# A change to a kernel

A Trainium2 kernel in raw Bass. Each change is traced through the code before it is run; then its result is given, and at the end why.

## The reference

~~~python
import numpy as np
import jax
import jax.numpy as jnp
def _softmax(x, axis=-1):
    return jax.nn.softmax(x, axis=axis)
def _gelu(x):
    return jax.nn.gelu(x, approximate=True)
def _silu(x):
    return jax.nn.silu(x)
def _sigmoid(x):
    return jax.nn.sigmoid(x)
def _layernorm(x, axis=-1, eps=1e-05):
    m = jnp.mean(x, axis=axis, keepdims=True)
    v = jnp.var(x, axis=axis, keepdims=True)
    return (x - m) / jnp.sqrt(v + eps)
def _scatter_add(tgt, idx, src, axis=0):
    return tgt.at[idx].add(src)
def _segment_sum(src, seg, n):
    return jax.ops.segment_sum(src, seg, n)
kernel_name = 'mk_macaron_d1_jaxref_r8_f149ac'
def setup_inputs(seed: int=0):
    np.random.seed(seed)
    _w = jnp.asarray
    def _L0_attn_setup():
        import jax, jax.numpy as jnp
        import numpy as np
        H = 512
        D = H // 4
        key = jax.random.key(seed)
        k1, k2, k3, k4, k5 = jax.random.split(key, 5)
        x = jax.random.normal(k1, (4, 512, H), dtype=jnp.float32)
        s_in = 1.0 / np.sqrt(H)
        Wqkv = jax.random.normal(k2, (H, 3 * D), dtype=jnp.float32) * s_in
        bqkv = jax.random.normal(k3, (3 * D,), dtype=jnp.float32) * 0.01
        Wo = jax.random.normal(k4, (D, H), dtype=jnp.float32) * (1.0 / np.sqrt(D))
        bo = jax.random.normal(k5, (H,), dtype=jnp.float32) * 0.01
        return {'x': x, 'Wqkv': Wqkv, 'bqkv': bqkv, 'Wo': Wo, 'bo': bo}
    _L0_attn_in = _L0_attn_setup()
    def _L0_ffn_setup():
        import jax, jax.numpy as jnp
        import numpy as np
        TOP_K = 2
        key = jax.random.key(seed)
        k0, k1, k2 = jax.random.split(key, 3)
        B, S, D, H, E = (4, 256, 512, 512, 8)
        sc = 1.0 / np.sqrt(D).astype(np.float32)
        x = jax.random.normal(k0, (B, S, D), dtype=jnp.float32)
        W_gate = jax.random.normal(k1, (D, E), dtype=jnp.float32) * sc
        b_gate = jnp.zeros((E,), dtype=jnp.float32)
        W_e = jax.random.normal(k2, (E, D, H), dtype=jnp.float32) * sc
        b_e = jnp.zeros((E, H), dtype=jnp.float32)
        return {'x': x, 'W_gate': W_gate, 'b_gate': b_gate, 'W_e': W_e, 'b_e': b_e}
    _L0_ffn_in = _L0_ffn_setup()
    _d = {'L0_attn_x': _L0_attn_in['x'], 'L0_attn_Wqkv': _L0_attn_in['Wqkv'], 'L0_attn_bqkv': _L0_attn_in['bqkv'], 'L0_attn_Wo': _L0_attn_in['Wo'], 'L0_attn_bo': _L0_attn_in['bo'], 'L0_ffn_W_gate': _L0_ffn_in['W_gate'], 'L0_ffn_b_gate': _L0_ffn_in['b_gate'], 'L0_ffn_W_e': _L0_ffn_in['W_e'], 'L0_ffn_b_e': _L0_ffn_in['b_e']}
    _x0 = _d['L0_attn_x']
    _d['L0_attn_x'] = jax.random.normal(jax.random.fold_in(jax.random.key(seed), 1), (4, 256, 512), dtype=_x0.dtype)
    del _x0
    return _d
def reference(L0_attn_x, L0_attn_Wqkv, L0_attn_bqkv, L0_attn_Wo, L0_attn_bo, L0_ffn_W_gate, L0_ffn_b_gate, L0_ffn_W_e, L0_ffn_b_e):
    def _L0_attn_ref(x, Wqkv, bqkv, Wo, bo):
        import jax, jax.numpy as jnp
        import numpy as np
        H = 512
        D = H // 4
        B, S, C = x.shape
        d = C // 4
        qkv = jnp.einsum('bsc,cf->bsf', x, Wqkv) + bqkv
        qkv = qkv.reshape(B, S, 3, d)
        q, k, v = (qkv[:, :, 0], qkv[:, :, 1], qkv[:, :, 2])
        scale = 1.0 / jnp.sqrt(jnp.float32(d)).astype(x.dtype)
        attn = jnp.einsum('bqd,bkd->bqk', q, k) * scale
        attn = jax.nn.softmax(attn, axis=-1)
        out = jnp.einsum('bqk,bkd->bqd', attn, v)
        return jnp.einsum('bqd,dc->bqc', out, Wo) + bo
    def _L0_ffn_ref(x, W_gate, b_gate, W_e, b_e):
        import jax, jax.numpy as jnp
        import numpy as np
        TOP_K = 2
        logits = x @ W_gate + b_gate
        _, top_idx = jax.lax.top_k(logits, TOP_K)
        y_all = jax.nn.relu(jnp.einsum('bsd,edh->bseh', x, W_e) + b_e)
        y = jnp.take_along_axis(y_all, top_idx[..., None], axis=2)
        return y.mean(axis=2)
    x = L0_attn_x
    x = x + 0.5 * _L0_ffn_ref(_layernorm(x, axis=-1), L0_ffn_W_gate, L0_ffn_b_gate, L0_ffn_W_e, L0_ffn_b_e)
    x = x + _L0_attn_ref(_layernorm(x, axis=-1), L0_attn_Wqkv, L0_attn_bqkv, L0_attn_Wo, L0_attn_bo)
    x = x + 0.5 * _L0_ffn_ref(_layernorm(x, axis=-1), L0_ffn_W_gate, L0_ffn_b_gate, L0_ffn_W_e, L0_ffn_b_e)
    return x
_drawn_inputs = setup_inputs
def setup_inputs(seed=0):
    import zlib
    import numpy as np
    out = dict(_drawn_inputs(seed))
    spreads = {'L0_ffn_b_gate': (0.0, 0.1), 'L0_ffn_b_e': (0.0, 0.1)}
    factors = {'L0_attn_bqkv': 2.964, 'L0_attn_bo': 4.171}
    for name, (base, spread) in spreads.items():
        noise = np.random.default_rng([zlib.crc32(name.encode()), seed]).standard_normal(out[name].shape)
        drawn = base * np.exp(spread * noise) if base else spread * noise
        out[name] = jnp.asarray(drawn.astype(out[name].dtype))
    for name, factor in factors.items():
        out[name] = (out[name] * factor).astype(out[name].dtype)
    return out
~~~

## The kernel

This version passes the check below. Parts that the changes do not touch are left out, as marked.

~~~python
from contextlib import ExitStack
import concourse.bass as bass
from concourse import mybir
P = 128
ALU = mybir.AluOpType
ACT = mybir.ActivationFunctionType
F32 = mybir.dt.float32
F32R = mybir.dt.float32r
BF16 = mybir.dt.bfloat16
I32 = mybir.dt.int32
U32 = mybir.dt.uint32
AX_X = mybir.AxisListType.X
EPS = 1e-5
TOP_K = 2
def macaron_kernel(nc, x_in, w_qkv, b_qkv, w_o, b_o, w_gate, b_gate, w_e, b_e, out):
    B, S, H = x_in.shape
    E, _, HO = w_e.shape
    D = w_o.shape[0]
    T = B * S
    NT = T // P
    NC = H // P
    TB = S // P
    J = NT * TOP_K
    JB = TB * TOP_K
    NS = T * TOP_K // P + E - 1
    WE = NC * H
    SCALE = float(D) ** -0.5
    HALF_MEAN = 0.5 / TOP_K
    NO_PAIR = 2 * TOP_K * T
    NY = (NS - 1, NS - 2)
    JA = (NT - TB) * TOP_K
    NA = -(-(JA * P - E * (P - 1)) // P)
    OUT = 64
    Q = P // NC
    assert S == 2 * P and D == P and HO == H and H == 512 and NT <= 8 and NT % 2 == 0
    assert T & (T - 1) == 0 and 3 < NA <= 6 and NS < OUT
    x_rows = x_in.rearrange("b s h -> (b s) h")
    out_rows = out.rearrange("b s h -> (b s) h")
    with ExitStack() as ctx:
        def sb(name, shape, dt=F32, at=ctx):
            return at.enter_context(nc.sbuf_tensor(name, shape, dt))
# ... lines 42 to 46 left out
        z_dram = [nc.dram_tensor(f"z_dram{f}", [TOP_K * T, H], F32, kind="Internal") for f in range(2)]
        XN = 4
        XG = 3
# ... lines 50 to 56 left out
        wlo = sb("wlo", [P, E * WE], F32R)
        be_bc = sb("be_bc", [P, E * H])
        with ExitStack() as late:
            xg_late = sb("xg_late", [P, XG, H], at=late)
# ... lines 61 to 67 left out
        bqk = sb("bqk", [P, 2])
        stats = sb("stats", [P, MR, 6])
        mv = sb("mv", [P, MR, 2])
        var_eps = sb("var_eps", [P, MR])
        rstd = sb("rstd", [P, MR])
        off = sb("off", [P, MR])
        neg_half = sb("neg_half", [P, TB])
# ... lines 75 to 81 stand in the diff
        ones = sb("ones", [P, P], BF16)
        iota_e = sb("iota_e", [P, E])
        iota_r = sb("iota_r", [P, P], BF16)
        iota_t = sb("iota_t", [P, NS])
        thresh = sb("thresh", [P, E, NT])
        part_id = sb("part_id", [P, 1])
        place_id = sb("place_id", [P, J])
        zeros_e = sb("zeros_e", [P, E])
        place_at = sb("place_at", [P, NT, TOP_K])
        incl = sb("incl", [P, E])
        bounds = sb("bounds", [P, 2, E])
        full = sb("full", [P, E])
        taken = sb("taken", [P, E])
        rank_f = sb("rank_f", [P, J])
        rank_u = sb("rank_u", [P, J], U32)
        slot_r = sb("slot_r", [P, J], U32)
# ... lines 98 to 112 stand in the diff
            with ExitStack() as part:
                xn_more = sb("xn_more", [P, NT - XN, H], at=part)
                ntile = sb("ntile", [P, E], at=part)
                excl = sb("excl", [P, E], at=part)
                start_t = sb("start_t", [P, J], at=part)
                slot_t = sb("slot_t", [P, J], at=part)
                place_lo = sb("place_lo", [P, NS], at=part)
                in_tile = sb("in_tile", [P, J, NS], at=part)
                mark = sb("mark", [P, 2, J, NS], BF16, at=part)
                above = sb("above", [P, E, NT], at=part)
                passed = sb("passed", [1, NS, E], at=part)
                row_hot = sb("row_hot", [P, J, P], BF16, at=part)
                picked = sb("picked", [P, NT, TOP_K, E], at=part)
# ... lines 126 to 131 stand in the diff
                v_ring = [sb(f"v{i}", [P, TB, D], at=part) for i in range(2)]
                prob = sb("prob", [P, TB, S], at=part)
                pt = sb("pt", [P, TB, S], at=part)
                ot = prob[:, 0, :]
                z_rows = sb("z_rows", [P, ZB, TOP_K, H], at=part)
            with ExitStack() as part:
                above_a = sb("above_a", [P, E, NT - 1], at=part)
                picked_a = sb("picked_a", [P, JA, 2, E], at=part)
                pair_a = sb("pair_a", [P, JA, 2], at=part)
                slot_a = sb("slot_a", [P, JA], at=part)
                out_a = sb("out_a", [P, JA], at=part)
                in_tile_a = sb("in_tile_a", [P, JA, NA], at=part)
                mark_a = sb("mark_a", [P, 2, JA, NA], BF16, at=part)
            with ExitStack() as part:
                xt_lo_late = sb("xt_lo_late", [P, 2, H], F32R, at=part)
                ypre_late = sb("ypre_late", [P, 2, H], at=part)
        with ExitStack() as shared:
            xg = sb("xg", [P, XG, H], at=shared)
# ... lines 150 to 167 left out
        def z_half(k, i, n):
            at = k * WE + i % 4 * H
            return (whi, wlo)[i // 4][:, at:at + n * H].bitcast(F32).rearrange("p (n h) -> p n h", h=H)
# ... lines 171 to 212 left out
        rank_read = sem("rank_read")
        in_tile_made = sem("in_tile_made")
        mark_made = sem("mark_made")
        row_made = sem("row_made")
# ... lines 217 to 221 left out
        gathered = [sem(f"gathered{s}") for s in range(XG)]
# ... lines 223 to 228 left out
        z_half_in = [[sem(f"z_half_loaded{k}_{i}") for i in range(NT // 2)] for k in range(TOP_K)]
        lower_added = sem("lower_added")
        z_first = [[sem(f"z_first{i}_{k}") for k in range(TOP_K)] for i in range(TB)]
# ... lines 232 to 251 left out
        norms = [u for b in range(B) for u in of("g0", b)] + of("att", 0) + of("att", 1)
        for b in range(B):
            tp_uses += (of("att", b + 1) if b + 1 < B else []) + (of("g1", b - 1) if b else [])
            norms += (of("g1", b - 1) if b else []) + (of("att", b + 2) if b + 2 < B else [])
        norms += of("g1", B - 1)
        tp_uses += [("exp1", 0)] + of("g1", B - 1) + [("exp1", t) for t in range(1, NS)]
        use_no = {u: n for n, u in enumerate(tp_uses)}
        norm_no = {u: n for n, u in enumerate(norms)}
# ... lines 260 to 266 left out
        def stores_from(s, upto):
            return sum(1 for n in range(upto) if xn_slot(n) == s and norms[n][0] != "att")
        LISTS = [(0, NS, J, g_ps), (0, NA, JA, v_ps), (NA, NS - NA, J, g_ps)]
        def marks(n):
            _, tiles, cols, _ = LISTS[n]
            if n == 1:
                return in_tile_a[:], mark_a[:]
            return in_tile[:, 0:cols, 0:tiles], mark[:, :, 0:cols, 0:tiles]
# ... lines 275 to 283 left out
        def split_lo(eng, n, done):
            eng.wait_ge(hi_made, n + 1)
            eng.tensor_tensor(half(wlo, n), half(raw, n), half(whi, n).bitcast(F32),
                              ALU.subtract).then_inc(done, 1)
        HEADS, STEP = (E, NA), 6
# ... lines 289 to 294 left out
        def _(sp):
# ... lines 296 to 300 left out
            def load_be(n):
                part = slice(n * E // 2, (n + 1) * E // 2)
                sp.dma_start(be_bc[:, n * E * H // 2:(n + 1) * E * H // 2],
                             b_e[part, :].rearrange("e h -> (e h)").partition_broadcast(P)
# ... lines 305 to 326 left out
            def wait_scatters(f, k):
                if k == 0:
                    sp.wait_ge(sent_made, f + 1)
                least = (T if k == 0 else T * TOP_K) // P // YB
# ... lines 331 to 334 left out
            def z_from(f, k):
                return z_dram[f].rearrange("(k t p) h -> k p t h", k=TOP_K, p=P)[k]
            for k in range(TOP_K):
# ... lines 338 to 340 left out
            for i in range(TB, NT):
                sp.wait_ge(x_ffn, i - ZB + 1)
                sp.dma_start(z_slot(i), z_dram[0].rearrange("(k t p) h -> t p k h", k=TOP_K, p=P)[i]
                             ).then_inc(z_in[i % ZB], 16)
            for k in range(TOP_K):
                wait_scatters(1, k)
                for i in range(0, NT, 2):
                    if k == 0 and i == NT // 2:
                        for s in range(XG):
                            sp.wait_ge(gathered[s], 16 * 2 * slot_uses(XG, s))
# ... lines 351 to 358 left out
        def _(pool):
# ... lines 360 to 370 left out
            pool.affine_select(out=before[:], in_=ones[:], compare_op=ALU.is_gt, fill=0.0, base=0,
# ... lines 372 to 384 left out
            pool.iota(place_id[:].rearrange("p (t k) -> p t k", k=TOP_K), pattern=[[P, NT], [0, TOP_K]],
# ... lines 386 to 389 left out
            for s in range(YB):
                pool.memset(sent_all[:].rearrange("p (k s) -> p k s", k=TOP_K)[:, :, s:s + 1],
# ... lines 392 to 403 left out
            def gather(f, t):
                if t >= XG:
                    pool.wait_ge(tp_full, use_no[(f"exp{f}", t - XG)] + 1)
                pool.indirect_dma_start(
                    out=xg_at(f, t % XG), out_offset=None, in_=xn_dram[f][0:T - S if f and t < NA else T, :],
                    in_offset=bass.IndirectOffsetOnAxis(ap=tok[:, t:t + 1], axis=0)
                ).then_inc(gathered[t % XG], 16)
            def scatter(f, t):
                pool.wait_ge(yrow_made, f * NS + t + 1)
                pool.indirect_dma_start(
                    out=z_dram[f][:, :], out_offset=bass.IndirectOffsetOnAxis(ap=place[:, t:t + 1], axis=0),
                    in_=yrow_at(f, t % YB), in_offset=None, bounds_check=TOP_K * T - 1, oob_is_err=False
                ).then_inc(scattered[t % YB], 16)
            def experts(f):
                def listed(n, upto):
                    pool.wait_ge(tok_made, n + 1)
                    for s in range(NT):
                        pool.wait_ge(xn_stored[s], 16 * stores_from(s, upto))
                if f:
                    pool.wait_ge(v_done, B)
                listed(f, norm_no[("g1", NT - TB)] if f else NT)
                for t in range(XG + 1):
# ... lines 426 to 434 stand in the diff
            def add_bo(b):
                pool.wait_ge(xn_made, norm_no[("att", min(TB * (b + 2), NT) - 1)] + 1)
                for i in range(TB * b, TB * (b + 1)):
                    pool.tensor_tensor(x[:, i, :], x[:, i, :], bo_bc[:], ALU.add).then_inc(bo_added, 1)
            for b in range(B):
                deviations("g0", b)
# ... lines 441 to 455 left out
        def _(act):
# ... lines 457 to 501 left out
            def experts(f):
                n0 = use_no[(f"exp{f}", 1)] - 1
                def hi_rows(t, full, done):
                    act.wait_ge(tp_full, full)
                    if done is not None:
# ... lines 507 to 509 left out
                def relu(t, made, sent):
                    if t < NY[f]:
                        act.wait_ge(ypre_made, made)
                    else:
                        act.wait_ge(exp_done, f * NS + t + 1)
                    if sent is not None:
                        act.wait_ge(scattered[t % YB], sent)
                    act.activation(yrow_at(f, t % YB), ypre_at(f, t % 2) if t < NY[f] else y_ps[t % 2][:], ACT.Relu,
# ... lines 518 to 520 left out
                def tile(t):
# ... lines 522 to 527 left out
                    relu(t, f * NY[0] + t + 1, sent(t) or None)
# ... lines 529 to 539 left out
                with act.Fori(first, LOOPS[f]) as r:
                    for j in range(STEP):
                        t = head + j
                        hi_rows(t + 1, r * STEP + (n0 + t + 2), r * STEP + (f * NS + t))
                        relu(t, r * STEP + (f * NY[0] + t + 1), r * (16 * STEP // YB) + sent(t))
# ... lines 545 to 553 left out
            def softmax(b):
# ... lines 555 to 558 left out
                for q in range(TB):
                    act.activation(prob[:, q, :], sp_ps[:, q * S:(q + 1) * S], ACT.Exp,
                                   bias=nmax[:, q:q + 1], scale=SCALE,
                                   accum_out=psumrow[:, q:q + 1]).then_inc(prob_made, 1)
# ... lines 563 to 620 left out
        def _(pe):
            def warm_up(n, bank=rk_ps):
                for _ in range(n):
                    pe.matmul(bank[:], ones[:], ones[:].unsqueeze(1).broadcast_to([P, 4, P]),
                              start=True, stop=True)
            def transpose_xn(kind, b):
                for i in range(TB * b, TB * (b + 1)):
# ... lines 628 to 634 left out
                    for c in range(NC):
                        last = pe.transpose(tp_ps[n % 2][:, c * P:(c + 1) * P],
                                            xn_at(m)[:, c * P:(c + 1) * P], ident[:])
                    last.then_inc(tp_full, 1)
            exp_uses = {n: int(kind[-1]) * NS + t for n, (kind, t) in enumerate(tp_uses) if kind[:3] == "exp"}
            def gate(f, b):
# ... lines 641 to 643 left out
                for c in range(NC):
                    last = pe.matmul(gate_ps[c * Q:(c + 1) * Q, :], wg[:, c, :], xt_gate[:, c, :],
                                     start=True, stop=True)
                last.then_inc(gate_done, 1)
            def transpose_logits(f, b):
                pe.wait_ge(gate_copied, f * B + b + 1)
                for i in range(TB):
                    last = pe.transpose(logit_ps[:, i, :, :].rearrange("p c q -> p (c q)"),
                                        logit_t[:, i * P:(i + 1) * P], ident[:])
# ... lines 653 to 659 stand in the diff
                if f and b == B - 1:
                    pe.wait_ge(rank_read, f * (B + 1) + b + 1)
                for i in range(TB * b, TB * (b + 1)):
                    for k in range(TOP_K):
                        pe.matmul(rank[:, i, :], before[:], onehot[:, i, k, :],
                                  start=(i == 0 and k == 0), stop=False, skip_group_check=True)
                        rest = onehot[:, i, k, :].unsqueeze(1).broadcast_to([P, NT - i, E])
                        last = pe.matmul(rank[:, i + 1:NT + 1, :], ones[:], rest,
                                         start=False, stop=(i == NT - 1 and k == TOP_K - 1),
                                         skip_group_check=True)
                last.then_inc(rank_done, 1)
            def token_list(n):
                _, tiles, cols, bank = LISTS[n]
                pe.wait_ge(mark_made, 2 * (n + 1))
                for j in range(cols):
                    if j % JB == 0:
                        pe.wait_ge(row_hot_made, ((n > 0) * J + j) // JB + 1)
                    last = pe.matmul(list_at(tiles, bank), row_hot[:, j, :], marks(n)[1][:, :, j, :],
                                     start=(j == 0), stop=(j == cols - 1))
                last.then_inc(list_done, 1)
                warm_up(WARM[n], sp_ps)
            def experts(f):
                n0 = use_no[(f"exp{f}", 1)] - 1
                def transposes(t, landed, free_sem, free):
                    pe.wait_ge(gathered[t % XG], landed)
                    pe.wait_ge(free_sem, free)
                    for c in range(NC):
# ... lines 687 to 693 stand in the diff
                        pe.wait_ge(ypre_made, read)
                    if f == 0 and t < E:
                        pe.wait_ge(hi_made, 2 * (t + 1))
                        pe.wait_ge(lo_made, 2 * (t + 1))
                    n = 0
                    if t >= NY[f]:
                        pe.matmul(y_ps[t % 2][:], ident[:], be_bc[:, bass.ds(e * H, H)], start=True, stop=False)
                        n = 1
                    hi, lo = xt_hi_at(f, t % 2), xt_lo_at(f, t % 2)
                    for rows, w in ((hi, whi), (hi, wlo), (lo, whi)):
                        if rows is lo:
# ... lines 705 to 710 stand in the diff
                                             start=(n == 0), stop=(rows is lo and c == NC - 1))
                            n += 1
                    last.then_inc(exp_done, 1)
                def landed(t):
                    return 16 * (f * slot_uses(XG, t % XG) + t // XG + 1)
                def next_transposes(t):
                    last = use_no[(f"exp{f}", t)] - 2
                    if t >= 2 and last in exp_uses:
                        transposes(t, landed(t), xt_made, exp_uses[last] + 1)
                    else:
                        transposes(t, landed(t), tp_copied, last + 1)
                def inside(t):
                    if f == 0 and t == 0:
# ... lines 724 to 740 stand in the diff
                    if f and t == 1:
                        count(1, B - 1)
                        next_transposes(2)
                next_transposes(0)
                if f == 0:
                    warm_up(3)
# ... lines 747 to 751 left out
                with pe.Fori(0, LOOPS[f]) as r:
                    for j in range(STEP):
                        t = HEADS[f] + j
                        transposes(t + 1, r * (16 * STEP // XG) + landed(t + 1), xt_made,
                                   r * STEP + (f * NS + t))
                        product(t, r * STEP + t, r * STEP + (n0 + t + 1), r * STEP + (f * NS + t + 1),
                                r * STEP + (f * NY[0] + t - 1))
                for t in range(REST[f], NS):
                    tile(t)
            def project_qk(b, first=0, end=2):
# ... lines 762 to 769 left out
                for j in range(first, end):
                    for c in range(NC):
                        last = pe.matmul(qk_ps[:, j * S:(j + 1) * S], wqkv[:, c, j * D:(j + 1) * D],
                                         xt_att[:, c, :], start=(c == 0), stop=(c == NC - 1))
                if end == 2:
                    last.then_inc(qk_done, 1)
            def project_v(b):
# ... lines 777 to 779 left out
                for i in range(TB):
                    for c in range(NC):
                        last = pe.matmul(v_ps[:, i * D:(i + 1) * D], xt_att[:, c, i * P:(i + 1) * P],
                                         wqkv[:, c, 2 * D:3 * D], start=(c == 0), stop=(c == NC - 1))
                last.then_inc(v_done, 1)
            def scores(b):
# ... lines 786 to 790 left out
                for q in range(TB):
                    last = pe.matmul(sp_ps[:, q * S:(q + 1) * S], qk[:, 0, q * P:(q + 1) * P],
                                     qk[:, 1, :], start=True, stop=True)
                last.then_inc(score_done, 1)
            def transpose_prob(b):
                pe.wait_ge(prob_made, TB * (b + 1))
                for k in range(TB):
                    for q in range(TB):
                        last = pe.transpose(sp_ps[:, k * S + q * P:k * S + (q + 1) * P],
                                            prob[:, q, k * P:(k + 1) * P], ident[:])
                last.then_inc(pt_done, 1)
            def mix_v(b):
                pe.wait_ge(pt_copied, b + 1)
                pe.wait_ge(v_made, b + 1)
                for k in range(TB):
                    last = pe.matmul(sp_ps[:, 0:S], v_ring[b % 2][:, k, :], pt[:, k, :],
                                     start=(k == 0), stop=(k == TB - 1))
                last.then_inc(ot_done, 1)
# ... lines 809 to 879 left out
        def _(dve):
            steps = [0]
            def step(ins):
                steps[0] += 1
                ins.then_inc(dve_step, 1)
                return steps[0]
            def link(ins):
                dve.wait_ge(dve_step, step(ins))
            def moments(kind, b):
                n = norm_no[(kind, TB * b)]
                s = n % MR
                read = []
                for i in range(TB):
# ... lines 893 to 897 left out
                    read.append(step(dve.bn_stats(stats[:, s + i, :], x[:, TB * b + i, :])))
                for i in range(TB):
                    dve.wait_ge(dve_step, read[i])
                    last = step(dve.bn_aggr(mv[:, s + i, :], stats[:, s + i, :]))
                dve.wait_ge(dve_step, last)
# ... lines 903 to 912 left out
            def normalise(kind, b):
                for i in range(TB * b, TB * (b + 1)):
                    n = norm_no[(kind, i)]
                    s = n % MR
                    if last_in_slot(n) is not None:
                        dve.wait_ge(tp_full, use_no[norms[last_in_slot(n)]] + 1)
# ... lines 919 to 923 left out
            def choose(f, b):
                m = f * B + b
                dve.wait_ge(logit_done, m + 1)
                dve.tensor_reduce(logit[:], logit_ps[:, :, :, 0:E].rearrange("p t c e -> p t e c"), AX_X, ALU.add
                                  ).then_inc(logit_read, 1)
                dve.wait_ge(logit_read, m + 1)
# ... lines 930 to 949 stand in the diff
            def pick_rank(f, b, n=1):
                tiles = slice(TB * b, TB * (b + n))
                dve.wait_ge(rank_done, f * B + b + n)
                dve.tensor_tensor(picked[:, tiles], onehot[:, tiles],
                                  rank[:, tiles, :].unsqueeze(2).broadcast_to([P, n * TB, TOP_K, E]),
                                  ALU.mult).then_inc(rank_read, n)
            def sum_rank(b, n=1):
                tiles = slice(TB * b, TB * (b + n))
                return dve.tensor_reduce(rank_f[:, pair_columns(b, n)],
                                         picked[:, tiles].rearrange("p t k e -> p (t k) e"), AX_X, ALU.add)
            def rank_to_int(b, n=1):
                return dve.tensor_copy(rank_u[:, pair_columns(b, n)], rank_f[:, pair_columns(b, n)])
            def rank_row(b, n=1):
                return dve.tensor_single_scalar(slot_r[:, pair_columns(b, n)], rank_u[:, pair_columns(b, n)],
                                                P - 1, ALU.bitwise_and)
            def rank_tile(b, n=1):
                return dve.tensor_single_scalar(rank_t[:, pair_columns(b, n)], rank_u[:, pair_columns(b, n)],
                                                P.bit_length() - 1, ALU.logical_shift_right)
            def split_rank(f, b, n=1):
                pick_rank(f, b, n)
                dve.wait_ge(rank_read, f * (B + 1) + b + n)
                link(sum_rank(b, n))
                link(rank_to_int(b, n))
                rank_row(b, n).then_inc(row_made, n)
                step(rank_tile(b, n))
            def row_hots(f, b, n=1):
                dve.wait_ge(row_made, f * B + b + n)
                dve.tensor_tensor(row_hot[:, pair_columns(b, n), :],
                                  iota_r[:].unsqueeze(1).broadcast_to([P, n * JB, P]),
                                  slot_r[:, pair_columns(b, n)].unsqueeze(2).broadcast_to([P, n * JB, P]),
                                  ALU.is_equal).then_inc(row_hot_made, n)
            def tile_experts(n):
                first, tiles, _, _ = LISTS[n]
                ends = bounds[0:1, 1, :] if n == 1 else incl[0:1, :]
                link(dve.tensor_tensor(passed[:, 0:tiles], iota_t[0:1, 0:tiles].unsqueeze(2).broadcast_to([1, tiles, E]),
                                       ends.unsqueeze(1).broadcast_to([1, tiles, E]), ALU.is_ge))
                link(dve.tensor_reduce(eid_f[:, first:first + tiles], passed[:, 0:tiles], AX_X, ALU.add))
                dve.tensor_scalar(eid[:, first:first + tiles], eid_f[:, first:first + tiles], float(E - 1), None,
                                  ALU.min).then_inc(eid_made, 1)
            def count_sent(f):
                n = -(-NS // YB)
                if f:
                    link(dve.tensor_scalar(incl[0:1, E - 2:E], incl[0:1, E - 2:E], float(NA), None, ALU.add))
                link(dve.tensor_tensor(used[:].rearrange("p (k s) n -> p k (s n)", k=TOP_K),
                                       slot_tiles[:].rearrange("p s n -> p (s n)").unsqueeze(1)
                                       .broadcast_to([1, TOP_K, YB * n]),
                                       incl[0:1, E - 2:E].unsqueeze(2).broadcast_to([1, TOP_K, YB * n]),
# ... lines 997 to 1003 left out
            def in_tiles(n, slots):
                _, tiles, cols, _ = LISTS[n]
                dve.tensor_tensor(marks(n)[0],
                                  iota_t[:, 0:tiles].unsqueeze(1).broadcast_to([P, cols, tiles]),
                                  slots.unsqueeze(2).broadcast_to([P, cols, tiles]), ALU.is_equal
                                  ).then_inc(in_tile_made, 1)
                dve.wait_ge(in_tile_made, n + 1)
                dve.tensor_tensor(marks(n)[1][:, 1], marks(n)[0],
                                  place_at[:].rearrange("p t k -> p (t k)")[:, 0:cols].unsqueeze(2)
                                  .broadcast_to([P, cols, tiles]), ALU.mult).then_inc(mark_made, 1)
            def tokens(n):
                first, tiles, _, bank = LISTS[n]
                part = slice(first, first + tiles)
                dve.wait_ge(list_done, n + 1)
                link(dve.tensor_scalar(place_lo[:, part], list_at(tiles, bank)[:, 0, :], float(NO_PAIR), None,
                                       ALU.add))
                link(dve.tensor_tensor(place[:, part], list_at(tiles, bank)[:, 1, :], place_lo[:, part], ALU.add))
                dve.tensor_single_scalar(tok[:, part], place[:, part], T - 1, ALU.bitwise_and
                                         ).then_inc(tok_made, 1)
            def slots_early():
                b = B - 2
                onehots = onehot[:, 0:NT - TB].rearrange("p t k e -> p (t k) e")
                pick_rank(1, b)
                dve.tensor_tensor(above_a[:], rank[:, NT - TB, :].unsqueeze(2).broadcast_to([P, E, NT - 1]),
                                  thresh[:, :, 1:NT], ALU.is_ge).then_inc(rank_read, 1)
                dve.wait_ge(rank_read, (B + 1) + B)
                rank_step = step(sum_rank(b))
                tile_step = step(dve.tensor_reduce(full[:], above_a[:], AX_X, ALU.add))
                dve.wait_ge(dve_step, rank_step)
                rank_step = step(rank_to_int(b))
                dve.wait_ge(dve_step, tile_step)
                tile_step = step(dve.tensor_tensor_scan(incl[:], full[:], zeros_e[:], 0.0, ALU.add, ALU.add))
                dve.wait_ge(dve_step, rank_step)
                rank_row(b).then_inc(row_made, 1)
                dve.wait_ge(dve_step, tile_step)
                step(dve.tensor_scalar(bounds[:, 0, 1:E], incl[:, 0:E - 1], float(NA), None, ALU.min))
                tile_step = step(dve.tensor_scalar(bounds[:, 1, :], incl[:], float(NA), None, ALU.min))
                rank_step = step(rank_tile(b))
                dve.wait_ge(dve_step, tile_step)
                link(dve.tensor_tensor(picked_a[:], onehots.unsqueeze(2).broadcast_to([P, JA, 2, E]),
                                       bounds[:].unsqueeze(1).broadcast_to([P, JA, 2, E]), ALU.mult))
                link(dve.tensor_reduce(pair_a[:], picked_a[:], AX_X, ALU.add))
                link(dve.tensor_tensor(slot_a[:], pair_a[:, :, 0], rank_t[:, 0:JA], ALU.add))
                link(dve.tensor_tensor(out_a[:], slot_a[:], pair_a[:, :, 1], ALU.is_ge))
                link(dve.scalar_tensor_tensor(out=slot_a[:], in0=out_a[:], scalar=float(OUT), in1=slot_a[:],
                                              op0=ALU.mult, op1=ALU.add))
                in_tiles(1, slot_a[:])
            def leave_early():
                step(dve.tensor_tensor(taken[:], bounds[:, 1, :], bounds[:, 0, :], ALU.subtract))
# ... lines 1053 to 1076 stand in the diff
                                       .broadcast_to([P, NT, TOP_K, E]), ALU.mult))
# ... lines 1078 to 1084 stand in the diff
                    dve.wait_ge(tp_copied, copied)
                    dve.tensor_tensor(xt_lo_at(f, t % 2), tp_ps[(n0 + t) % 2][:],
                                      xt_hi_at(f, t % 2).bitcast(F32), ALU.subtract).then_inc(xt_made, 1)
                def bias(t, tile_no, done, used):
                    e = dve.value_load(eid[0:1, bass.ds(tile_no, 1)], min_val=0, max_val=E - 1)
                    dve.wait_ge(exp_done, done)
                    if used is not None:
                        dve.wait_ge(yrow_made, used)
                    dve.tensor_tensor(ypre_at(f, t % 2), y_ps[t % 2][:],
                                      be_bc[:, bass.ds(e * H, H)], ALU.add).then_inc(ypre_made, 1)
                halves = list(range(LO_AHEAD, 2 * E)) if f == 0 else []
# ... lines 1096 to 1101 stand in the diff
                        tile_experts(2)
                    if t + 1 < NS:
                        lo_rows(t + 1, n0 + t + 2)
                    if t < NY[f]:
                        bias(t, t, f * NS + t + 1, f * NS + t - 1 if f or t >= 2 else None)
                    if f and t == 1:
                        slots(1)
# ... lines 1109 to 1115 left out
                for t in range(HEADS[f]):
# ... lines 1117 to 1119 left out
                    if f and t == NA - 1:
# ... lines 1121 to 1133 left out
            def add_z_batch(b):
                tiles = range(TB * b, TB * (b + 1))
                lower = []
                for i in tiles:
                    dve.wait_ge(z_in[i % ZB], 16 * (i // ZB))
                    lower.append(step(dve.tensor_tensor(x[:, i, :], x[:, i, :], z_slot(i)[:, 0, :], ALU.add)))
                for i, done in zip(tiles, lower):
# ... lines 1141 to 1143 left out
            def add_bv(b):
# ... lines 1145 to 1147 left out
                dve.tensor_tensor(v_ring[b % 2][:], v_ps[:, 0:TB * D].rearrange("p (t d) -> p t d", t=TB),
                                  bv_bc[:].unsqueeze(1).broadcast_to([P, TB, D]), ALU.add
                                  ).then_inc(v_made, 1)
            for b in range(B):
                moments("g0", b)
                if b:
                    offsets(b - 1)
            offsets(B - 1)
            dve.wait_ge(const_made, CONSTS)
# ... lines 1157 to 1171 stand in the diff
            tile_experts(0)
            for n in range(2, LO_AHEAD):
                split_lo(dve, n, lo_made)
            experts(0)
            for i in range(TB):
                dve.wait_ge(z_first[i][0], 16)
# ... lines 1178 to 1187 left out
            def score_max(b):
# ... lines 1189 to 1191 left out
                link(dve.tensor_reduce(smax[:], sp_ps[:].rearrange("p (q k) -> p q k", q=TB), AX_X, ALU.max))
                dve.tensor_scalar(nmax[:], smax[:], -SCALE, None, ALU.mult).then_inc(nmax_made, 1)
            def invert_sums(b):
                dve.wait_ge(prob_made, TB * (b + 1))
                link(dve.reciprocal(pinv[:], psumrow[:]))
            def add_attention(b, first=0, end=TB):
                for q in range(first, end):
# ... lines 1199 to 1201 left out
                    dve.scalar_tensor_tensor(out=x[:, i, :], in0=wo_bank(b, q)[:], scalar=pinv[:, q:q + 1],
# ... lines 1203 to 1213 left out
                normalise("att", b + 2)
                invert_sums(b)
                add_attention(b)
            b = B - 1
            score_max(b - 1)
            dve.wait_ge(x_att, TB * (b - 1))
            moments("g1", b - 2)
            add_bv(b)
            choose(1, b - 3)
            normalise("g1", b - 2)
            invert_sums(b - 1)
            add_attention(b - 1)
            dve.wait_ge(x_att, TB * b)
            moments("g1", b - 1)
            split_rank(1, b - 3)
            normalise("g1", b - 1)
            choose(1, b - 2)
            score_max(b)
            split_rank(1, b - 2)
            row_hots(1, b - 3, 2)
            choose(1, b - 1)
            slots_early()
            row_hots(1, b - 1)
            invert_sums(b)
            add_attention(b, 0, 1)
            tokens(1)
            add_attention(b, 1)
            dve.wait_ge(x_att, TB * B)
            moments("g1", b)
            tile_experts(1)
            normalise("g1", b)
# ... lines 1245 to 1273 left out
~~~

## The check

Each version is built for the chip and then run in the instruction-level simulator with its race detector on. The run must end, and the outputs must be finite and agree with the reference within bounds. A version can fail by a data race, a semaphore race, a deadlock, NaN or inf, wrong values, a read of memory that it has not written, or a refusal by the build. The simulator fills memory that was never written with NaN and refuses most reads of bytes that still belong to an earlier tile.

## Change 1, to the kernel above

~~~diff
--- before.py
+++ after.py
@@ -75,7 +75,7 @@
         logit_t = sb("logit_t", [P, S])
         logit = sb("logit", [P, TB, E])
         top = sb("top", [P, TB, 8])
-        topi = sb("topi", [P, TB, 8], U32)
+        topi = sb("topi", [P, NT, 8], U32)
         onehot = sb("onehot", [P, NT, TOP_K, E], BF16)
         ident = sb("ident", [P, P])
         before = sb("before", [P, P], BF16)
@@ -98,15 +98,12 @@
         rank_t = sb("rank_t", [P, J], U32)
         place = sb("place", [P, NS], U32)
         tok = sb("tok", [P, NS], U32)
-        eid_f = sb("eid_f", [1, NS])
         eid = sb("eid", [1, NS], I32)
         slot_tiles = sb("slot_tiles", [1, YB, -(-NS // YB)])
         sent_all = sb("sent_all", [1, TOP_K * YB])
         sent = sb("sent", [1, TOP_K * YB], I32)
-        nmax = sb("nmax", [P, TB])
-        smax = sb("smax", [P, TB])
-        psumrow = sb("psumrow", [P, TB])
-        pinv = sb("pinv", [P, TB])
+        soft = sb("soft", [P, 4, TB])
+        nmax, smax, psumrow, pinv = (soft[:, i, :] for i in range(4))
         with ExitStack() as shared:
             xn = sb("xn", [P, XN, H], at=shared)
             xt_gate = sb("xt_gate", [P, NC, S], at=shared)
@@ -126,6 +123,7 @@
                 used = sb("used", [1, TOP_K * YB, -(-NS // YB)], at=part)
                 sent_f = sb("sent_f", [1, TOP_K * YB], at=part)
                 yrow_late = sb("yrow_late", [P, H], at=part)
+                eid_f = sb("eid_f", [1, NS], at=part)
             with ExitStack() as part:
                 xt_att = sb("xt_att", [P, NC, S], at=part)
                 qk = sb("qk", [P, 2, S], at=part)
@@ -426,9 +424,15 @@
                     if f and t == 2:
                         deviations("g1", B - 1)
                     gather(f, t)
-                for t in range(NS):
-                    if f and t + XG + 1 == NA:
-                        listed(2, len(norms))
+                if f:
+                    for t in range(XG + 1, NA):
+                        gather(f, t)
+                    for t in range(XG):
+                        scatter(f, t)
+                    listed(2, len(norms))
+                    for t in range(NA, 2 * XG + 1):
+                        gather(f, t)
+                for t in range(XG if f else 0, NS):
                     if t + XG + 1 < NS:
                         gather(f, t + XG + 1)
                     scatter(f, t)
@@ -653,7 +657,10 @@
                 last.then_inc(logit_done, 1)
             def count(f, b):
                 pe.wait_ge(onehot_made, f * B + b + 1)
-                if b:
+                if f == 0:
+                    if b >= 2:
+                        pe.wait_ge(rank_read, 2)
+                elif b:
                     pe.wait_ge(rank_read, f * (B + 1) + b)
                 elif f:
                     pe.wait_ge(rank_read, B + 1)
@@ -687,7 +694,7 @@
                         last = pe.transpose(tp_ps[(n0 + t) % 2][:, c * P:(c + 1) * P],
                                             xg_at(f, t % XG)[:, c * P:(c + 1) * P], ident[:])
                     last.then_inc(tp_full, 1)
-                def product(t, tile_no, copied, made, read, between=None):
+                def product(t, tile_no, copied, made, read, between=None, ahead=None):
                     e = pe.value_load(eid[0:1, bass.ds(tile_no, 1)], min_val=0, max_val=E - 1)
                     pe.wait_ge(tp_copied, copied)
                     if read is not None:
@@ -705,6 +712,8 @@
                             if between is not None:
                                 between()
                             pe.wait_ge(xt_made, made)
+                        if w is wlo and ahead is not None:
+                            ahead()
                         for c in range(NC):
                             last = pe.matmul(y_ps[t % 2][:], rows[:, c * P:(c + 1) * P],
                                              w[:, bass.ds(e * WE + c * H, H)],
@@ -724,17 +733,18 @@
                         next_transposes(1)
                     if f and t == 0:
                         transpose_xn("g1", B - 1)
+                    if f and t == NA - 1:
+                        next_transposes(t + 1)
+                def inside_high(t):
                     if f and t == 1:
                         transpose_logits(1, B - 1)
                     if f and t == 3:
                         token_list(2)
-                    if f and t == NA - 1:
-                        next_transposes(t + 1)
                 def tile(t):
                     if t and t + 1 < NS and not (f and t in (1, NA - 1)):
                         next_transposes(t + 1)
                     product(t, t, use_no[(f"exp{f}", t)] + 1, f * NS + t + 1,
-                            f * NY[0] + t - 1 if f or t >= 2 else None, lambda: inside(t))
+                            f * NY[0] + t - 1 if f or t >= 2 else None, lambda: inside(t), lambda: inside_high(t))
                     if f and t == 0:
                         next_transposes(1)
                         gate(1, B - 1)
@@ -930,20 +940,21 @@
                 tops = [step(dve.max(top[:, i, :], logit[:, i, :])) for i in range(TB)]
                 for i in range(TB):
                     dve.wait_ge(dve_step, tops[i])
-                    last = step(dve.max_index(topi[:, i, :], top[:, i, :], logit[:, i, :]))
+                    last = step(dve.max_index(topi[:, TB * b + i, :], top[:, i, :], logit[:, i, :]))
                 dve.wait_ge(dve_step, last)
                 dve.tensor_tensor(onehot[:, TB * b:TB * (b + 1), :, :],
                                   iota_e[:].unsqueeze(1).unsqueeze(1).broadcast_to([P, TB, TOP_K, E]),
-                                  topi[:, :, 0:TOP_K].unsqueeze(3).broadcast_to([P, TB, TOP_K, E]),
+                                  topi[:, TB * b:TB * (b + 1), 0:TOP_K].unsqueeze(3).broadcast_to([P, TB, TOP_K, E]),
                                   ALU.is_equal).then_inc(onehot_made, 1)
-                tiles = slice(TB * b, TB * (b + 1))
+            def places(b, n=1):
+                tiles = slice(TB * b, TB * (b + n))
                 for k in range(TOP_K):
-                    placed = step(dve.tensor_tensor(place_at[:, tiles, k:k + 1], topi[:, :, k:k + 1],
-                                                    topi[:, :, 1 - k:2 - k], ALU.is_gt))
+                    placed = step(dve.tensor_tensor(place_at[:, tiles, k:k + 1], topi[:, tiles, k:k + 1],
+                                                    topi[:, tiles, 1 - k:2 - k], ALU.is_gt))
                 dve.wait_ge(dve_step, placed)
                 step(dve.scalar_tensor_tensor(
                     out=place_at[:, tiles, :], in0=place_at[:, tiles, :], scalar=float(T),
-                    in1=place_id[:, pair_columns(b)].rearrange("p (t k) -> p t k", k=TOP_K),
+                    in1=place_id[:, pair_columns(b, n)].rearrange("p (t k) -> p t k", k=TOP_K),
                     op0=ALU.mult, op1=ALU.add))
             def pair_columns(b, n=1):
                 return slice(JB * b, JB * (b + n))
@@ -1053,24 +1064,25 @@
                 link(dve.tensor_scalar(out_a[:], out_a[:], -float(OUT), float(OUT), ALU.mult, ALU.add))
                 link(dve.tensor_tensor(rank_t[:, 0:JA], rank_t[:, 0:JA], out_a[:], ALU.add))
             def tile_starts(f):
-                pick_rank(f, B - 1)
+                n = 1 if f else 2
+                pick_rank(f, B - n, n)
                 dve.tensor_tensor(above[:], rank[:, NT, :].unsqueeze(2).broadcast_to([P, E, NT]),
                                   thresh[:], ALU.is_gt).then_inc(rank_read, 1)
                 dve.wait_ge(rank_read, (f + 1) * (B + 1) + f)
-                rank_step = step(sum_rank(B - 1))
+                rank_step = step(sum_rank(B - n, n))
                 tile_step = step(dve.tensor_reduce(ntile[:], above[:], AX_X, ALU.add))
                 dve.wait_ge(dve_step, rank_step)
-                rank_step = step(rank_to_int(B - 1))
+                rank_step = step(rank_to_int(B - n, n))
                 dve.wait_ge(dve_step, tile_step)
                 if f:
                     link(dve.tensor_tensor(full[:], ntile[:], taken[:], ALU.subtract))
                 tile_step = step(dve.tensor_tensor_scan(incl[:], full[:] if f else ntile[:], zeros_e[:], 0.0,
                                                         ALU.add, ALU.add))
                 dve.wait_ge(dve_step, rank_step)
-                rank_row(B - 1).then_inc(row_made, 1)
+                rank_row(B - n, n).then_inc(row_made, n)
                 dve.wait_ge(dve_step, tile_step)
                 tile_step = step(dve.tensor_tensor(excl[:], incl[:], ntile[:], ALU.subtract))
-                step(rank_tile(B - 1))
+                step(rank_tile(B - n, n))
                 dve.wait_ge(dve_step, tile_step)
             def slots(f):
                 link(dve.tensor_tensor(picked[:], onehot[:], excl[:].unsqueeze(1).unsqueeze(1)
@@ -1078,7 +1090,7 @@
                 link(dve.tensor_reduce(start_t[:], picked[:].rearrange("p t k e -> p (t k) e"), AX_X, ALU.add))
                 link(dve.tensor_tensor(slot_t[:], start_t[:], rank_t[:], ALU.add))
                 in_tiles(2 * f, slot_t[:])
-                row_hots(f, B - 1)
+                row_hots(f, B - (1 if f else 2), 1 if f else 2)
             def experts(f):
                 n0 = use_no[(f"exp{f}", 1)] - 1
                 def lo_rows(t, copied):
@@ -1096,6 +1108,7 @@
                 def tile(t):
                     if f and t == 1:
                         choose(1, B - 1)
+                        places(B - 1)
                         tile_starts(1)
                     if f and t == 3:
                         tokens(2)
@@ -1157,15 +1170,12 @@
             choose(0, 0)
             split_lo(dve, 0, lo_made)
             choose(0, 1)
-            split_rank(0, 0)
-            row_hots(0, 0)
             split_lo(dve, 1, lo_made)
+            split_rank(0, 0, 2)
             choose(0, 2)
-            split_rank(0, 1)
-            row_hots(0, 1)
+            row_hots(0, 0, 2)
             choose(0, 3)
-            split_rank(0, 2)
-            row_hots(0, 2)
+            places(0, B)
             tile_starts(0)
             slots(0)
             tokens(0)
~~~

### Trace

1. Hunks in order.
 - `topi` grows to [P, NT, 8].
 - `eid_f` moves into the first `part` of `shared`; `nmax, smax, psumrow, pinv` become slices of `soft`.
 - The Pool `experts` loop is reordered for f=1.
 - `count` changes its `rank_read` wait for f=0.
 - `product` gains `ahead`, and `inside` is split into `inside` and `inside_high`.
 - `choose` loses its `place_at` writes, which become `places(b, n)`.
 - `tile_starts` and `slots` take two batches for f=0.
 - DVE `tile(1)` gains `places(B - 1)`.
 - The f=0 DVE prologue batches `split_rank` and `row_hots` and adds `places(0, B)`.

2. Constants: B=4, TB=2, NT=8, J=16, JB=4, JA=12, NS=23, NA=5, XG=3, T=1024, E=8.

3. `soft` and `topi`. `soft[:, i, :]` is [P, TB] with unit step, so `nmax[:, q:q + 1]` and `pinv[:]` keep their shapes. `topi` grows by 192 bytes per partition. `eid_f` is [1, NS], 92 bytes, and moves beside `used` and `sent_f`, which the same phases use. It is written and read only inside `tile_experts`, which a `link` orders. One question remains: `tile_experts(1)` runs before expert phase 1, when the attention `part` may still hold those bytes. `xn_more` alone is longer than `xt_att` and `qk` together, so `eid_f` cannot overlap those two, but an overlap with `z_rows` depends on `ZB` and `YB`, which are left out.

4. Pool, f=1. The first loop gathers 0..3. Then `range(4, 5)` gathers 4, scatters 0, 1, 2 follow, `listed(2, ...)` runs, and `range(5, 7)` gathers 5 and 6. The main loop starts at t=3 with gather 7 and scatter 3, and its last gather is 22 at t=18. Each gather and each scatter occurs once. Does `listed(2)` wait on something behind it? `tok_made` 3 comes from `tokens(2)` in DVE tile 3, which needs `token_list(2)` in PE tile 3. PE tile 3 needs gather 3, already issued. PE tile 4 needs gather 4, also issued before `listed`. Gather 5 is first needed in `inside(4)`. Scatter 2 needs relu 2, which precedes all of these. No cycle appears.

5. `rank_read`, f=0. `split_rank(0, 0, 2)` waits `rank_done` 2 and adds 2. `count(0, 1)` no longer waits and cannot overlap a read, since no read of `rank` starts before `rank_done` 2. `count(0, 2)` and `count(0, 3)` wait for 2. `tile_starts(0)` runs `pick_rank(0, 2, 2)`, waits `rank_done` 4, adds 2 (4), then `above` adds 1 (5), and its wait is 1*5+0=5. For f=1, `count(1, 0)` waits 5, the two `split_rank` calls reach 7, `slots_early` reaches 9, and `tile_starts(1)` reaches 11, equal to 2*5+1. All counts agree.

6. `row_made` and `row_hot_made`. f=0: `split_rank` adds 2, `row_hots(0, 0, 2)` waits 2, `rank_row(2, 2)` reaches 4, and `row_hots(0, 2, 2)` waits 4. `row_hot_made` ends at 4, and `token_list(0)` needs at most 15//4+1=4. f=1 adds 2+1+1 and ends at 8, and `token_list(2)` needs 31//4+1=8. These match.

7. `ahead`. It fires before the (hi, wlo) pass, and `between` fires before (lo, whi). In tile 1, `transpose_logits(1, 3)` needs `gate(1, 3)`, issued after `product(0)`. In tile 3, `token_list(2)` needs `mark_made` 6, which DVE's `slots(1)` gives in tile 1. DVE tile 1 needs `exp_done` of tile 1 and `count(1, 3)`, both issued earlier by PE. Both callbacks already ran inside an open `y_ps` group, so the bank use there is unaltered.

8. `place_at`. Who writes it now? Only `places`. The diff calls it as `places(0, B)` in the f=0 prologue and `places(B - 1)` in DVE tile 1 of f=1. The printed f=1 sequence is `choose(1, b - 3)`, `choose(1, b - 2)`, `choose(1, b - 1)`, `slots_early()`, with no `places` among them. The left-out lines are unaltered and cannot call a new name. Hence for f=1, tiles 0..5 of `place_at` keep the choices of the first FFN. `slots_early` calls `in_tiles(1, ...)`, which reads `place_at` columns 0:12, and `in_tiles(2, ...)` reads all 16, of which only 12..15 are fresh.

9. Does staleness matter? For each token the two entries are `place_id` plus T for the pair with the larger expert index. Stale bits still send the two pairs to two distinct rows, and `tok` masks with `T - 1`, so gathers remain right. The sum of both halves would also be right if both halves were loaded after all scatters. The load of the lower half is earlier, however. `wait_scatters(1, 0)` waits for `sent_made`, and `count_sent` takes `incl[0:1, E - 2:E]`: k=0 waits only for the tiles of experts 0..6. That relies on no lower row belonging to expert 7.

10. Take a token whose first choice pair was (7, 3) and whose second is (3, 7). The stale bits are (1, 0), so the expert 7 pair at k=1 goes to the lower half. Its tile lies after those the wait covers. The input x has changed by an FFN and an attention, so among 768 tokens, about a quarter of which choose expert 7, many such orders are expected.

11. Effect. `z_dram[1]` is a separate Internal tensor, never written before phase 1. The loads for i=0 and i=2 issue as soon as k=0 passes; only from i=4 is there a further wait on `gathered`. The expert 7 tiles still have matmuls, relu and scatter ahead, so those rows are most likely unwritten and hold NaN when read. A chip could add whatever they hold into x and store it. The DMA page states that only the completion semaphore orders a DMA after an earlier one, and this load waits on no semaphore count that includes those scatters.

12. How it shows. The scatter's destination is named as all of `z_dram[f][:, :]`, and in the passing code expert 7's scatters already run beside the lower-half load, and scatters of different slots run beside each other. A detector going by named ranges would therefore have flagged the passing version. One going by real rows would call this a data race.

13. Weighing. Steps 3 to 7 show no certain fault; `eid_f` is a lesser risk. Missing `places` for batches 0..2 of the second FFN is certain in the code. The forecast is failure, most likely as NaN from unwritten `z_dram[1]` rows, with a data race on the same rows as the next candidate.

Verdict before the run: it produces NaN or inf (chance of passing: 6 in 100).

### Result

The version produced NaN or inf.

~~~text
NonfiniteError: z_dram1 has 9728 nan elements, 7.421875%
~~~

## Trying a fix

Steps 8 to 11 found it: `place_at` is stale for batches 0 to 2. The 9728 NaN elements are 19 rows of 512 in a 256-row `z_dram1` read (131072 elements, 7.421875%). The second FFN needs `places(0, B - 1)` before `slots_early()`, whose marks read columns 0:12.

~~~diff
--- before.py
+++ after.py
@@ -1243,4 +1243,5 @@
             row_hots(1, b - 3, 2)
             choose(1, b - 1)
+            places(0, B - 1)
             slots_early()
             row_hots(1, b - 1)
~~~

All three `choose` calls have filled `topi` tiles 0 to 5, and the `link` waits of `slots_early` cover the new `place_at` writes before `in_tiles(1, ...)` reads them. Expert 7 then always lands in the upper half. The added instructions use only `dve_step`, so no other count moves. The remaining risk is a fault hidden behind the NaN, such as the moved `eid_f` bytes; the printed sizes suggest that these are idle then. Chance of passing: 91 in 100.

The patched version passed the check.

The run confirms the added call, though the patched version was not run on a chip. The call cures the fault and keeps the split of `places` from `choose`. It gives up nothing of the change. `topi` keeps each batch, so the call has to follow `choose(1, b - 1)`, and its writes have to be waited for before `in_tiles(1, ...)` reads them. The place in the patch was run. The forecast's "the printed sizes suggest that these are idle" is a guess: `ZB` and `YB` are left out. No run tested the `eid_f` move alone.

## Why change 1 failed

The rule comes from the code: the k=0 wait stands for every writer of the lower half only while expert 7, always the larger index, goes to the upper half. Before the change `choose` itself refreshed `place_at`. A chip could load whatever those DRAM rows held before the scatter landed and add it to `x`, because a DMA is ordered after another only by waiting on its completion semaphore, as the Trainium skill's page "DMA: Bandwidth & Descriptors" states.

The trace in hindsight. Steps 8 to 11 decided it, and they hold. Step 7 is loose: the printed `in_tiles` raises `mark_made` once per list, while `token_list` waits for two per list, so `slots(1)` gives only half of that count and the other half stands in left-out lines. Recounting agrees: NA = 5, NS = 23, `rank_read` 5 and 11, `row_hot_made` 8, and the pair (7, 3) then (3, 7) gives stale bits (1, 0).

Step 3's `eid_f` doubt rested on the left-out `ZB` and `YB`; the patched version keeps that placement, so the check does not object to it. Step 9 rested partly on left-out lines of `count_sent` and `wait_scatters`. Step 12's account of the detector was a guess; the result shows only that NaN was reported first. That the NaN would have reached the output was not run.

To carry over. When a write is split out of a helper that runs in two phases, list every call of the old helper and check that the new one follows it before the next read. Stale values from the first phase can look harmless, yet break a wait whose count assumes the fresh ones.
